# A change to a kernel

A Trainium2 kernel in raw Bass. Each change is traced through the code before it is run; then its result is given, and at the end why.

## The inputs

From the reference program:

~~~python
kernel_name = 'mk_perceiver_d1_seqx_r4_e09b77'
~~~

The reference program's inputs, by name, type and shape:

~~~text
x: float32 [16, 64, 512]
ctx_2048: float32 [16, 1601, 512]
L0_xattn_q_w: float32 [512, 512]
L0_xattn_q_b: float32 [512]
L0_xattn_k_w: float32 [512, 512]
L0_xattn_k_b: float32 [512]
L0_xattn_v_w: float32 [512, 512]
L0_xattn_v_b: float32 [512]
L0_xattn_k_img_w: float32 [512, 512]
L0_xattn_k_img_b: float32 [512]
L0_xattn_v_img_w: float32 [512, 512]
L0_xattn_v_img_b: float32 [512]
L0_xattn_o_w: float32 [512, 512]
L0_xattn_o_b: float32 [512]
L0_xattn_norm_q_w: float32 [512]
L0_xattn_norm_k_w: float32 [512]
L0_xattn_norm_k_img_w: float32 [512]
L0_attn_w_q: float32 [512, 512]
L0_attn_w_k: float32 [512, 512]
L0_attn_w_v: float32 [512, 512]
L0_attn_w_o: float32 [512, 512]
L0_ffn_SU_ug: float32 [512]
L0_ffn_SU_dp: float32 [2048]
L0_ffn_Wscale_ug: float32 [4096]
L0_ffn_Wscale_dp: float32 [512]
L0_ffn_W_up: float32 [2048, 512]
L0_ffn_W_gate: float32 [2048, 512]
L0_ffn_W_down: float32 [512, 2048]
~~~

## The kernel

This version passes the check below. Parts that the changes do not touch are left out, as marked.

~~~python
from contextlib import ExitStack
import concourse.bass as bass
from concourse import mybir
ALU = mybir.AluOpType
ACT = mybir.ActivationFunctionType
F32 = mybir.dt.float32
F32R = mybir.dt.float32r
BF16 = mybir.dt.bfloat16
AX_X = mybir.AxisListType.X
P = 128
D = 512
C = D // P
B = 16
L = 64
NT = B * L // P
T = B * L
HD = 32
NP = 8
# ... lines 19 to 21 left out
UNITS = TXT // TU + 1
TILES = 3
KEYS = TXT + IU
INTER = 2048
NF = INTER // P
RND = 12582912.0
SM_SCALE = float(HD) ** -0.5
class Count:
    def __init__(self, eng, sem):
        self.eng, self.sem, self.base, self.n = eng, sem, 0, 0
    def step(self, ins):
        ins.then_inc(self.sem, 1)
        self.n += 1
    def settle(self):
        self.eng.wait_ge(self.sem, self.base + self.n)
def wait_from(eng, sem, value):
    if isinstance(value, int) and value <= 0:
        return
    eng.wait_ge(sem, value)
def unit_shape(u):
    return (TU, TU // TILES, u * TU) if u < UNITS - 1 else (IU, IU // TILES, TXT)
def layernorm(dve, me, src, dst, stats, mv, rstd, src_done, var_done, rstd_done, dst_done=None):
    for t in range(NT):
        if src_done is not None:
            dve.wait_ge(src_done, t + 1)
        me.step(dve.bn_stats(stats[:, t, :], src[:, t, :]))
    me.settle()
    for t in range(NT):
        me.step(dve.bn_aggr(mv[:, t, :], stats[:, t, :]))
    me.settle()
    dve.tensor_scalar(rstd[:, :, 1], mv[:, :, 1], 1e-5, None, ALU.add).then_inc(var_done, 1)
    dve.wait_ge(rstd_done, 1)
    for t in range(NT):
        ins = dve.tensor_scalar(dst[:, t, :], src[:, t, :], mv[:, t, 0:1], rstd[:, t, 0:1], ALU.subtract, ALU.mult)
        if dst_done is None:
            me.step(ins)
        else:
            ins.then_inc(dst_done, 1)
def build_queries(nc, io, keep):
    with ExitStack() as ctx:
        def sb(name, shape, dt=F32):
            return ctx.enter_context(nc.sbuf_tensor(name, shape, dt))
        def ps(name):
            return ctx.enter_context(nc.psum_tensor(name, [P, 512], F32))
        def sem(name):
            return ctx.enter_context(nc.semaphore(name))
        x = sb("a_x", [P, NT, D])
        raw = sb("a_raw", [P, 2, C * D])
# ... lines 70 to 72 left out
        ident = sb("a_ident", [P, P])
        stats = sb("a_stats", [P, NT, 6])
        mv = sb("a_mv", [P, NT, 2])
        rstd = sb("a_rstd", [P, NT, 2])
        mhalf = sb("a_mhalf", [P, NT])
        xnT = sb("a_xnT", [P, 2, C, P])
        q = sb("a_q", [P, NT, D])
        junk = sb("a_junk", [P, D])
# ... lines 81 to 88 stand in the diff
        raw_in = [sem("a_raw_in0"), sem("a_raw_in1")]
        hi_done, lo_done = sem("a_hi_done"), sem("a_lo_done")
        dve_self, pool_self = sem("a_dve_self"), sem("a_pool_self")
        var_done, rstd_done, xn_done = sem("a_var_done"), sem("a_rstd_done"), sem("a_xn_done")
# ... lines 93 to 99 stand in the diff
            @block.sync
            def _(sp):
                sp.dma_start(x[:], io["x"]).then_inc(x_in, 16)
                sp.dma_start(ident[:], io["ident"]).then_inc(small_in, 16)
# ... lines 104 to 112 left out
                for c in range(C):
                    for half in range(2):
                        for v in range(2):
                            sp.wait_ge(qh_done, n + 1)
# ... lines 117 to 126 stand in the diff
                me.step(pool.memset(mhalf[:], -0.5))
                me.settle()
                pool.wait_ge(var_done, 1)
                pool.tensor_tensor(rstd[:, :, 0], rstd[:, :, 1], mhalf[:], ALU.pow).then_inc(rstd_done, 1)
                for n in range(4):
                    pool.wait_ge(hi_done, n + 1)
                    pool.tensor_tensor(keep["w_lo"][:, n, :], raw[:, n % 2, :],
                                       keep["w_hi"][:, n, :].bitcast(F32), ALU.subtract).then_inc(lo_done, 1)
                pool.wait_ge(ssq_done, 1)
                pool.tensor_tensor(rq[:, :, 0], rq[:, :, 1], mhalf[:], ALU.pow).then_inc(rq_done, 1)
            @block.scalar
            def _(act):
# ... lines 139 to 149 left out
                for c in range(C):
                    for half in range(2):
                        for v in range(2):
# ... lines 153 to 162 stand in the diff
            def _(dve):
                me = Count(dve, dve_self)
                dve.wait_ge(x_in, 16)
# ... lines 166 to 180 left out
                for t in range(NT):
                    dve.tensor_scalar(q[:, t, :], q[:, t, :], rq[:, t, 0:1], None, ALU.mult).then_inc(q_done, 1)
                dve.wait_ge(w_done, 1)
                n = 0
                for c in range(C):
# ... lines 186 to 193 stand in the diff
            def _(pe):
                pe.wait_ge(small_in, 48)
# ... lines 196 to 225 left out
def build_cross(nc, io, keep):
    w_hi = keep["w_hi"][:].rearrange("p w (c n) -> p w c n", c=C)
    w_lo = keep["w_lo"][:].rearrange("p w (c n) -> p w c n", c=C)
    with ExitStack() as ctx:
        def sb(name, shape, dt=F32):
            return ctx.enter_context(nc.sbuf_tensor(name, shape, dt))
        def ps(name):
            return ctx.enter_context(nc.psum_tensor(name, [P, 512], F32))
        def sem(name):
            return ctx.enter_context(nc.semaphore(name))
        raw = sb("b_raw", [P, C * TU])
        hi = [sb("b_hi0", [P, C * TU], F32R), sb("b_hi1", [P, C * TU], F32R)]
        lo = [sb("b_lo0", [P, C * TU], F32R), sb("b_lo1", [P, C * TU], F32R)]
# ... lines 239 to 251 left out
        ident = sb("b_ident", [P, P])
        ones = sb("b_ones", [P, P])
# ... lines 254 to 257 left out
        mhalf = sb("b_mhalf", [P, TILES])
# ... lines 259 to 268 left out
        o_ps = ps("b_o")
        const_in, ctx_in, q_in, o_out = sem("b_const_in"), sem("b_ctx_in"), sem("b_q_in"), sem("b_o_out")
        hi_done, lo_done, zeroed = sem("b_hi_done"), sem("b_lo_done"), sem("b_zeroed")
# ... lines 272 to 274 left out
        v_mm, v_done, s_mm, s_done = sem("b_v_mm"), sem("b_v_done"), sem("b_s_mm"), sem("b_s_done")
# ... lines 276 to 279 left out
        dve_self, pool_self = sem("b_dve_self"), sem("b_pool_self")
        TT = (UNITS - 1) * TILES
        GROUPS = [(p, t0, 4) for p in range(NP) for t0 in range(0, TT, 4)] + [(p, TT, TILES) for p in range(NP)]
        NG = len(GROUPS)
# ... lines 284 to 286 left out
        LATE = NP - C
        def copied(eng, b, n):
            if n in by_act:
                eng.wait_ge(pta_done, len(by_act) * b + by_act.index(n) + 1)
            else:
                eng.wait_ge(ptv_done, len(by_dve) * b + by_dve.index(n) + 1)
# ... lines 293 to 295 left out
        with nc.Block() as block:
# ... lines 297 to 314 left out
                def step(b, last=False):
                    for u in range(2, UNITS):
                        load(b, u)
                    if not last:
                        load(b + 1, 0)
                    load_q(b, 1)
                    if not last:
                        load(b + 1, 1)
                        load_q(b + 1, 0)
                    sp.wait_ge(oT_done, b + 1)
                    sp.nop(nofuse=True)
                    sp.dma_start(keep["o_spill"][:, :, bass.ds(b * L, L)],
                                 oT[:].rearrange("p (c n) -> p c n", c=C)).then_inc(o_out, 16)
# ... lines 328 to 337 left out
            def _(pool):
# ... lines 339 to 341 left out
                pool.memset(mhalf[:], -0.5).then_inc(zeroed, 1)
                pool.wait_ge(zeroed, 4)
# ... lines 344 to 353 stand in the diff
                def step(b, bb, last=False):
# ... lines 355 to 364 stand in the diff
                        for oc in (2, 3):
                            pool.wait_ge(pool_self, 3 * g + oc - 1)
                            pool.wait_ge(sq_done, C * g + oc + 1)
                            ins = pool.tensor_tensor(ssum[:, 0:n], ssum[:, 0:n], sq[:, oc % 2, 0:n], ALU.add)
# ... lines 369 to 374 stand in the diff
                    pool.wait_ge(ratio_done, b + 1)
                    pool.wait_ge(eimg_done, NP * (b + 1))
                    pool.tensor_tensor(S[:, :, TXT:TXT + IMG], S[:, :, TXT:TXT + IMG],
                                       ratio[:].unsqueeze(2).broadcast_to([P, NP, IMG]), ALU.mult).then_inc(pimg_done, 1)
# ... lines 379 to 388 left out
            def _(act):
                def keys(b, u, oc):
# ... lines 391 to 395 left out
                    nc.scalar.activation(kh[:, oc, 0:n], k_ps[oc % 2][:, 0:n], ACT.Identity,
                                         bias=bias).then_inc(kh_done, 1)
                    if oc >= 2:
                        act.wait_ge(pool_self, 3 * g + 1)
                    else:
# ... lines 401 to 406 stand in the diff
                                         accum_out=sums[:, v, p:p + 1]).then_inc(eimg_done if v else etxt_done, 1)
                def finish(b):
# ... lines 409 to 411 left out
                    for n in by_act:
                        p, t0, k = GROUPS[n]
                        m = tile_shape(t0)[0]
                        act.wait_ge(pt_mm, NG * b + n + 1)
                        act.wait_ge(pv_mm, NG * b + n - 1)
                        nc.scalar.copy(pt[n % 2][0:m, 0:k, :],
                                       pt_ps[n % 4][0:m, 0:k * P].rearrange("p (k n) -> p k n", k=k)).then_inc(pta_done, 1)
# ... lines 419 to 441 stand in the diff
            @block.vector
            def _(dve):
                def keys(b, u, oc):
# ... lines 445 to 543 left out
            def _(pe):
                def keys(b, u, slot):
# ... lines 546 to 551 left out
                    pe.wait_ge(lo_done, g + 1)
                    for oc in range(C):
                        if u:
                            scores(b, u - 1, oc)
# ... lines 556 to 563 stand in the diff
                            pe.matmul(out, w_hi[:, w, c, o], h[:, c, :], start=c == 0, stop=False)
# ... lines 565 to 567 left out
                def values(b, u, slot, t):
                    g = UNITS * b + u
                    n, m, _ = unit_shape(u)
                    h = hi[slot][:, 0:C * n].rearrange("p (c n) -> p c n", c=C)
                    l = lo[slot][:, 0:C * n].rearrange("p (c n) -> p c n", c=C)
# ... lines 573 to 580 stand in the diff
                        pe.matmul(out, h[:, c, k], w_hi[:, w, c, :], start=c == 0, stop=False)
                        pe.matmul(out, h[:, c, k], w_lo[:, w, c, :], start=False, stop=False)
                        last = pe.matmul(out, l[:, c, k], w_hi[:, w, c, :], start=False, stop=c == C - 1)
                    last.then_inc(v_mm, 1)
# ... lines 585 to 667 left out
def build_self(nc, io, keep):
    with ExitStack() as ctx:
        def sb(name, shape, dt=F32):
            return ctx.enter_context(nc.sbuf_tensor(name, shape, dt))
        def ps(name):
            return ctx.enter_context(nc.psum_tensor(name, [P, 512], F32))
        def sem(name):
            return ctx.enter_context(nc.semaphore(name))
        x = keep["x"]
        attnT = sb("c_attnT", [P, C, T])
        xn = sb("c_xn", [P, NT, D])
        qT = sb("c_qT", [P, C, T])
        kT = sb("c_kT", [P, C, T])
        V = sb("c_V", [P, NT, D])
        wo = sb("c_wo", [P, C, D])
# ... lines 683 to 689 stand in the diff
        wscale = sb("c_wscale", [P, 4])
        ident = sb("c_ident", [P, P])
        identb = sb("c_identb", [P, P], BF16)
        ones = sb("c_ones", [P, P])
        mask = sb("c_mask", [P, L])
        block4 = sb("c_block4", [P, 4])
        mhalf = sb("c_mhalf", [P, NT])
        stats = sb("c_stats", [P, NT, 6])
        mv = sb("c_mv", [P, NT, 2])
        rstd = sb("c_rstd", [P, NT, 2])
# ... lines 700 to 712 left out
        t_ps = [ps("c_t0"), ps("c_t1")]
# ... lines 714 to 722 stand in the diff
        xq_done, xqT_mm, xqT_done = sem("c_xq_done"), sem("c_xqT_mm"), sem("c_xqT_done")
        diag_done, row_mm, row_done = sem("c_diag_done"), sem("c_row_mm"), sem("c_row_done")
        qk_mm, qk_done, v_mm, v_done = sem("c_qk_mm"), sem("c_qk_done"), sem("c_v_mm"), sem("c_v_done")
        qd_done, s_mm, s_done = sem("c_qd_done"), sem("c_s_mm"), sem("c_s_done")
        shift_done, exp_done, p_done = sem("c_shift_done"), sem("c_exp_done"), sem("c_p_done")
# ... lines 728 to 739 stand in the diff
                if half == 0 and t >= 1:
                    act.wait_ge(pv_mm, t)
                src = t_ps[half][:, :].rearrange("p (h n) -> p h n", h=8)
                for bb in range(2):
                    rows = slice(bb * L, (bb + 1) * L)
                    nc.scalar.copy(ptb[rows, half * 8:half * 8 + 8, bb, :], src[rows]).then_inc(pt_done, 1)
            act.wait_ge(pv_mm, t + 1)
            nc.scalar.copy(xn[:, t, :], o_ps[t % 2][:, :]).then_inc(o_done, 1)
# ... lines 748 to 778 stand in the diff
                    if t >= 1:
                        pool.wait_ge(s_mm, 2 * t)
                    for bb in range(2):
                        at = t * P + bb * L
                        pool.tensor_tensor(qd[:, bb, :, :, :].rearrange("p c e (h n) -> p c (e h) n", h=2),
                                           qT[:, :, at:at + L].unsqueeze(2).broadcast_to([P, C, 4, L]),
                                           block4[:].unsqueeze(1).unsqueeze(3).broadcast_to([P, C, 4, L]),
                                           ALU.mult).then_inc(qd_done, 1)
            @block.scalar
            def _(act):
# ... lines 789 to 798 stand in the diff
                        nc.scalar.copy(xqT[:, :, t * P:(t + 1) * P],
                                       t_ps[t % 2][:, 0:256].bitcast(BF16).rearrange("p (c n) -> p c n", c=C)
# ... lines 801 to 814 left out
            def _(dve):
                me = Count(dve, dve_self)
                def quantise(src, w):
# ... lines 818 to 828 left out
                    for t in range(NT):
                        me.step(dve.tensor_scalar(src[:, t, :], src[:, t, :], xscale[:, 0, t:t + 1], RND, ALU.mult, ALU.add))
                        me.settle()
                        dve.tensor_scalar(xq[:, t, :], src[:, t, :], RND, None, ALU.subtract).then_inc(xq_done, 1)
                dve.wait_ge(const_in, N_CONST)
                me.step(dve.tensor_tensor(vbs[:], vb[:, 0, :], vb[:, 1, :], ALU.add))
                me.settle()
# ... lines 836 to 856 stand in the diff
                for t in range(NT):
# ... lines 858 to 887 left out
                def probs(t):
                    slot = t % 2
                    s = S[:, slot, :, :, :].rearrange("p a b n -> p (a b) n")
                    dve.wait_ge(exp_done, t + 1)
                    me.step(dve.tensor_reduce(ssum[:, slot, :], s, AX_X, ALU.add))
                    me.settle()
                    me.step(dve.reciprocal(ssum[:, slot, :], ssum[:, slot, :]))
                    me.settle()
                    dve.tensor_tensor(s, s, ssum[:, slot, :].unsqueeze(2).broadcast_to([P, 2 * NP, L]),
# ... lines 897 to 905 stand in the diff
                    dve.wait_ge(y_mm, t + 1)
                    dve.scalar_tensor_tensor(out=x[:, t, :], in0=m_ps[t % 2][:, :], scalar=dq[:, t:t + 1], in1=x[:, t, :],
                                             op0=ALU.mult, op1=ALU.add).then_inc(x2_done, 1)
            @block.tensor
            def _(pe):
# ... lines 911 to 924 stand in the diff
                        pe.wait_ge(xq_done, n0 + t + 1)
# ... lines 926 to 1002 left out
def build_down(nc, io, keep):
    with ExitStack() as ctx:
        def sb(name, shape, dt=F32):
            return ctx.enter_context(nc.sbuf_tensor(name, shape, dt))
        def sem(name):
            return ctx.enter_context(nc.semaphore(name))
# ... lines 1009 to 1021 stand in the diff
                eng.wait_ge(sum_done, stage)
                eng.wait_ge(diff_done, stage)
            src, dst = wd[stage % 2], wd[(stage + 1) % 2]
# ... lines 1025 to 1029 left out
            ins.then_inc(done, 1)
        with nc.Block() as block:
            @block.sync
# ... lines 1033 to 1080 stand in the diff
        def sb(name, shape, dt=F32):
            return ctx.enter_context(nc.sbuf_tensor(name, shape, dt))
        def sem(name):
            return ctx.enter_context(nc.semaphore(name))
        x = keep["x"]
        xn = sb("z_xn", [P, NT, D])
        z_hi = sb("z_hi", [P, C, T], F32R)
        z_lo = sb("z_lo", [P, C, T], F32R)
        ident = sb("z_ident", [P, P])
# ... lines 1090 to 1092 left out
        mhalf = sb("z_mhalf", [P, NT])
        stats = sb("z_stats", [P, NT, 6])
        mv = sb("z_mv", [P, NT, 2])
        rstd = sb("z_rstd", [P, NT, 2])
        t_ps = [ctx.enter_context(nc.psum_tensor(f"z_t{i}", [P, 512], F32)) for i in range(4)]
        m_ps = [ctx.enter_context(nc.psum_tensor(f"z_m{i}", [P, 512], F32)) for i in range(4)]
        const_in, hadr_done, dve_self, zeroed = sem("z_const_in"), sem("z_hadr_done"), sem("z_dve_self"), sem("z_zeroed")
        var_done, rstd_done, xn_done = sem("z_var_done"), sem("z_rstd_done"), sem("z_xn_done")
        zT_mm, zh_done, zl_done = sem("z_zT_mm"), sem("z_zh_done"), sem("z_zl_done")
        y_mm, yh_done, yl_done = sem("z_y_mm"), sem("z_yh_done"), sem("z_yl_done")
# ... lines 1103 to 1105 left out
            def _(sp):
                for name, t in (("ident", ident), ("had", had), ("su_ug_cols", su)):
                    sp.dma_start(t[:], io[name]).then_inc(const_in, 16)
            @block.gpsimd
            def _(pool):
                pool.memset(mhalf[:], -0.5).then_inc(zeroed, 1)
                pool.wait_ge(zeroed, 1)
                pool.wait_ge(var_done, 1)
                pool.tensor_tensor(rstd[:, :, 0], rstd[:, :, 1], mhalf[:], ALU.pow).then_inc(rstd_done, 1)
            @block.scalar
            def _(act):
                act.wait_ge(const_in, 48)
                nc.scalar.copy(hadr[:], had[:]).then_inc(hadr_done, 1)
                for n, (c, half) in enumerate(GROUPS):
                    act.wait_ge(zT_mm, n + 1)
                    nc.scalar.activation(z_hi[:, c, half * 512:(half + 1) * 512], t_ps[n % 4][:, :], ACT.Copy,
                                         scale=su[:, c:c + 1]).then_inc(zh_done, 1)
                for n, (c, half) in enumerate(GROUPS):
                    act.wait_ge(y_mm, n + 1)
                    nc.scalar.copy(keep["y_hi"][:, c, half * 512:(half + 1) * 512], m_ps[n % 4][:, :]).then_inc(yh_done, 1)
# ... lines 1126 to 1161 left out
def build_ffn(nc, io, keep, out):
    HALF = T // 2
    with ExitStack() as ctx:
        def sb(name, shape, dt=F32):
            return ctx.enter_context(nc.sbuf_tensor(name, shape, dt))
        def sem(name):
            return ctx.enter_context(nc.semaphore(name))
        x, y_hi, y_lo = keep["x"], keep["y_hi"], keep["y_lo"]
        wraw = [sb(f"f_wraw{i}", [P, 2 * C * P]) for i in range(2)]
        whi = [sb(f"f_whi{i}", [P, 2, C, P], F32R) for i in range(2)]
        wlo = [sb(f"f_wlo{i}", [P, 2, C, P], F32R) for i in range(2)]
        h = sb("f_h", [P, 2, HALF])
# ... lines 1174 to 1191 stand in the diff
            act.wait_ge(h_done, n + 1)
            if half:
                act.wait_ge(y_mm, 4)
            nc.scalar.copy(h_hi[:, f, :], h[:, n % 2, :]).then_inc(hhi_done, 1)
        with nc.Block() as block:
# ... lines 1197 to 1214 stand in the diff
                for n in range(2 * NF):
                    pool.wait_ge(w_in[n % 2], 16 * (n // 2 + 1))
                    if n >= 2:
                        pool.wait_ge(u_mm, n - 1)
                    pool.tensor_copy(whi[n % 2][:].rearrange("p a c n -> p (a c n)"), wraw[n % 2][:]).then_inc(whi_done, 1)
                    pool.wait_ge(whi_done, n + 1)
                    pool.tensor_tensor(wlo[n % 2][:].rearrange("p a c n -> p (a c n)"), wraw[n % 2][:],
                                       whi[n % 2][:].rearrange("p a c n -> p (a c n)").bitcast(F32),
                                       ALU.subtract).then_inc(wlo_done, 1)
            @block.scalar
            def _(act):
                act.wait_ge(scales_done, 1)
                for half in range(2):
                    for f in range(NF):
                        n = half * NF + f
                        act.wait_ge(g_mm, n + 1)
                        if n >= 2:
# ... lines 1232 to 1243 stand in the diff
                    n = half * NF + f
# ... lines 1245 to 1249 left out
                for half in range(2):
                    for f in range(NF):
# ... lines 1252 to 1254 left out
                        dve.scalar_tensor_tensor(out=h[:, n % 2, :], in0=u_ps[n % 2][:, :], scalar=scales[:, 0, f:f + 1],
# ... lines 1256 to 1266 stand in the diff
                for half in range(2):
                    cols = slice(half * HALF, (half + 1) * HALF)
                    for f in range(NF):
                        n = half * NF + f
                        pe.wait_ge(wlo_done, n + 1)
                        for which, bank, done, mm in ((1, g_ps, gate_done, g_mm), (0, u_ps, h_done, u_mm)):
                            if n >= 2:
                                pe.wait_ge(done, n - 1)
                            for c in range(C):
                                pe.matmul(bank[n % 2][:, :], whi[n % 2][:, which, c, :], y_hi[:, c, cols], start=c == 0, stop=False)
                                pe.matmul(bank[n % 2][:, :], whi[n % 2][:, which, c, :], y_lo[:, c, cols], start=False, stop=False)
                                last = pe.matmul(bank[n % 2][:, :], wlo[n % 2][:, which, c, :], y_hi[:, c, cols],
# ... lines 1279 to 1285 stand in the diff
                            pe.wait_ge(y_done, n - 1)
                        tok = slice(t * P, (t + 1) * P)
                        for f in range(NF):
                            pe.matmul(y_ps[n % 2][:, :], h_hi[:, f, tok], wd_hi[:, f, :], start=f == 0, stop=False)
                            pe.matmul(y_ps[n % 2][:, :], h_hi[:, f, tok], wd_lo[:, f, :], start=False, stop=False)
                            last = pe.matmul(y_ps[n % 2][:, :], h_lo[:, f, tok], wd_hi[:, f, :], start=False, stop=f == NF - 1)
                        last.then_inc(y_mm, 1)
# ... lines 1293 to 1299 stand in the diff
        keep["w_hi"] = ctx.enter_context(nc.sbuf_tensor("w_hi", [P, 4, C * D], F32R))
        keep["w_lo"] = ctx.enter_context(nc.sbuf_tensor("w_lo", [P, 4, C * D], F32R))
# ... lines 1302 to 1305 left out
    with ExitStack() as ctx:
        keep["x"] = ctx.enter_context(nc.sbuf_tensor("x", [P, NT, D], F32))
        build_self(nc, io, keep)
        keep["y_hi"] = ctx.enter_context(nc.sbuf_tensor("y_hi", [P, C, T], F32R))
        keep["y_lo"] = ctx.enter_context(nc.sbuf_tensor("y_lo", [P, C, T], F32R))
# ... lines 1311 to 1363 left out
    arrays, io = {}, {}
# ... lines 1365 to 1367 left out
        io[name] = nc.dram_tensor(f"in_{name}", a.shape, mybir.dt.from_np(a.dtype), kind="ExternalInput").ap()
# ... lines 1369 to 1373 left out
~~~

## The check

Each version is built for the chip and then run in the instruction-level simulator with its race detector on. The run must end, and the outputs must be finite and agree with the reference within bounds. A version can fail by a data race, a semaphore race, a deadlock, NaN or inf, wrong values, a read of memory that it has not written, or a refusal by the build. The simulator fills memory that was never written with NaN and refuses most reads of bytes that still belong to an earlier tile.

## Change 1, to the kernel above

~~~diff
--- before.py
+++ after.py
@@ -81,8 +81,8 @@
         ssq = sb("a_ssq", [P, NT])
         rq = sb("a_rq", [P, NT, 2])
         wqk = sb("a_wqk", [P, 2, C])
-        qh = sb("a_qh", [P, 2, 512], F32R)
-        ql = sb("a_ql", [P, 2, 512], F32R)
+        qh = sb("a_qh", [P, 4, 512], F32R)
+        ql = sb("a_ql", [P, 4, 512], F32R)
         t_ps = [ps("a_t0"), ps("a_t1")]
         q_ps = [ps("a_q0"), ps("a_q1")]
         x_in, small_in, wq_in = sem("a_x_in"), sem("a_small_in"), sem("a_wq_in")
@@ -93,7 +93,7 @@
         xT_mm, xT_done, q_mm = sem("a_xT_mm"), sem("a_xT_done"), sem("a_q_mm")
         ssq_done, rq_done, q_done = sem("a_ssq_done"), sem("a_rq_done"), sem("a_q_done")
         qT_mm, qh_done, ql_done = sem("a_qT_mm"), sem("a_qh_done"), sem("a_ql_done")
-        spilled = [sem("a_spilled0"), sem("a_spilled1")]
+        spilled = [sem(f"a_spilled{n}") for n in range(4)]
         w_done = sem("a_w_done")
         weights = ["k_w", "v_w", "k_img_w", "v_img_w"]
         with nc.Block() as block:
@@ -117,10 +117,10 @@
                             sp.wait_ge(ql_done, n + 1)
                             for part, src in enumerate((qh, ql)):
                                 sp.dma_start(keep["q_spill"][v, part, :, c, half * 512:(half + 1) * 512],
-                                             src[:, n % 2, :].bitcast(F32)).then_inc(spilled[n % 2], 16)
+                                             src[:, n % 4, :].bitcast(F32)).then_inc(spilled[n % 4], 16)
                             n += 1
                 for done in spilled:
-                    sp.wait_ge(done, 16 * n)
+                    sp.wait_ge(done, 8 * n)
             @block.gpsimd
             def _(pool):
                 me = Count(pool, pool_self)
@@ -153,10 +153,10 @@
                             act.wait_ge(qT_mm, n // 2 + 1)
                             if n % 2:
                                 act.wait_ge(ql_done, n)
-                            if n >= 2:
-                                act.wait_ge(spilled[n % 2], 32 * (n // 2))
-                                act.wait_ge(ql_done, n - 1)
-                            nc.scalar.activation(qh[:, n % 2, :], t_ps[(n // 2) % 2][:, :], ACT.Copy,
+                            if n >= 4:
+                                act.wait_ge(spilled[n % 4], 32 * (n // 4))
+                                act.wait_ge(ql_done, n - 3)
+                            nc.scalar.activation(qh[:, n % 4, :], t_ps[(n // 2) % 2][:, :], ACT.Copy,
                                                  scale=wqk[:, v, c:c + 1]).then_inc(qh_done, 1)
                             n += 1
             @block.vector
@@ -186,8 +186,8 @@
                     for half in range(2):
                         for v in range(2):
                             dve.wait_ge(qh_done, n + 1)
-                            dve.scalar_tensor_tensor(out=ql[:, n % 2, :], in0=t_ps[(n // 2) % 2][:, :],
-                                                     scalar=wqk[:, v, c:c + 1], in1=qh[:, n % 2, :].bitcast(F32),
+                            dve.scalar_tensor_tensor(out=ql[:, n % 4, :], in0=t_ps[(n // 2) % 2][:, :],
+                                                     scalar=wqk[:, v, c:c + 1], in1=qh[:, n % 4, :].bitcast(F32),
                                                      op0=ALU.mult, op1=ALU.subtract).then_inc(ql_done, 1)
                             n += 1
             @block.tensor
@@ -344,10 +344,6 @@
                 def split(b, u, slot):
                     g = UNITS * b + u
                     n = unit_shape(u)[0] * C
-                    pool.wait_ge(ctx_in, 16 * (g + 1))
-                    wait_from(pool, v_mm, TILES * (g - 1))
-                    pool.nop(nofuse=True)
-                    pool.tensor_copy(hi[slot][:, 0:n], raw[:, 0:n]).then_inc(hi_done, 1)
                     pool.wait_ge(hi_done, g + 1)
                     pool.tensor_tensor(lo[slot][:, 0:n], raw[:, 0:n], hi[slot][:, 0:n].bitcast(F32),
                                        ALU.subtract).then_inc(lo_done, 1)
@@ -355,10 +351,6 @@
                     for u in range(UNITS):
                         g = UNITS * b + u
                         n, m, _ = unit_shape(u)
-                        if u + 1 < UNITS:
-                            split(b, u + 1, (UNITS * bb + u + 1) % 2)
-                        elif not last:
-                            split(b + 1, 0, (UNITS * bb + u + 1) % 2)
                         pool.wait_ge(sq_done, C * g + 2)
                         wait_from(pool, norm_mm, g)
                         pool.tensor_tensor(ssum[:, 0:n], sq[:, 0, 0:n], sq[:, 1, 0:n], ALU.add).then_inc(pool_self, 1)
@@ -369,6 +361,10 @@
                             ins.then_inc(pool_self, 1)
                         if u == 0 and not (isinstance(b, int) and b == 0):
                             scale_img(b - 1)
+                        if u + 1 < UNITS:
+                            split(b, u + 1, (UNITS * bb + u + 1) % 2)
+                        elif not last:
+                            split(b + 1, 0, (UNITS * bb + u + 1) % 2)
                         pool.wait_ge(ms_done, g + 1)
                         pool.tensor_tensor(ms[0:m, 1, :], ms[0:m, 0, :], mhalf[0:m, :], ALU.pow).then_inc(r_done, 1)
                 def scale_img(b):
@@ -401,6 +397,12 @@
                         wait_from(act, pool_self, 3 * g)
                     nc.scalar.activation(sq[:, oc % 2, 0:n], k_ps[oc % 2][:, 0:n], ACT.Square,
                                          bias=bias).then_inc(sq_done, 1)
+                def high(b, u, slot):
+                    g = UNITS * b + u
+                    n = unit_shape(u)[0] * C
+                    act.wait_ge(ctx_in, 16 * (g + 1))
+                    wait_from(act, v_mm, TILES * (g - 1))
+                    nc.scalar.copy(hi[slot][:, 0:n], raw[:, 0:n]).then_inc(hi_done, 1)
                 def exp(b, v, p):
                     cols = slice(0, TXT) if v == 0 else slice(TXT, TXT + IMG)
                     nc.scalar.activation(S[:, p, cols], S[:, p, cols], ACT.Exp, bias=nm[:, v, p:p + 1],
@@ -419,23 +421,31 @@
                     act.wait_ge(rs_mm, b + 1)
                     wait_from(act, oT_done, b)
                     nc.scalar.copy(rs_b[:], n_ps[:, 0:C * L]).then_inc(rs_done, 1)
-                def step(b):
+                def step(b, bb, last=False):
                     first = isinstance(b, int) and b == 0
                     for u in range(UNITS):
                         for oc in range(C):
                             keys(b, u, oc)
                             if u == 0 and not first:
-                                exp(b - 1, 0, LATE + oc) if LATE + oc < NP else None
+                                exp(b - 1, 0, LATE + oc)
+                        if u + 1 < UNITS:
+                            high(b, u + 1, (UNITS * bb + u + 1) % 2)
+                        elif not last:
+                            high(b + 1, 0, (UNITS * bb + u + 1) % 2)
                         if u == 0 and not first:
                             finish(b - 1)
                     act.wait_ge(max_done, 2 * b + 1)
                     for p in range(LATE):
                         exp(b, 0, p)
                 act.wait_ge(const_in, 80)
-                step(0)
-                step(1)
-                with act.Fori(2, B) as b:
-                    step(b)
+                high(0, 0, 0)
+                step(0, 0)
+                step(1, 1)
+                with act.Fori(1, B // 2 - 1) as i:
+                    step(2 * i, 0)
+                    step(2 * i + 1, 1)
+                step(B - 2, 0)
+                step(B - 1, 1, last=True)
                 for p in range(LATE, NP):
                     exp(B - 1, 0, p)
                 finish(B - 1)
@@ -556,8 +566,6 @@
                         elif not (isinstance(b, int) and b == 0):
                             scores(b - 1, UNITS - 1, oc)
                         wait_from(pe, kl_done, C * g + oc - 1)
-                        if u == 0 and oc < 2 and not (isinstance(b, int) and b < 2):
-                            copied(pe, b - 2, NG - 2 + oc)
                         out = k_ps[oc % 2][:, 0:n]
                         o = slice(oc * P, (oc + 1) * P)
                         for c in range(C):
@@ -573,8 +581,6 @@
                     w = 2 * (u // (UNITS - 1)) + 1
                     bank = (TILES * u + t) % 2
                     wait_from(pe, v_done, TILES * g + (0 if u == 0 and t < 2 else t - 1))
-                    if u == 0 and t < 2 and not (isinstance(b, int) and b == 0):
-                        copied(pe, b - 1, NG - 4 + t)
                     out = v_ps[bank][0:m, :]
                     k = slice(t * m, (t + 1) * m)
                     for c in range(C):
@@ -683,7 +689,7 @@
         ob_row = sb("c_ob_row", [P, D])
         vb = sb("c_vb", [P, 2, C])
         vbs = sb("c_vbs", [P, C])
-        wraw = sb("c_wraw", [P, 2, C * D])
+        wraw = sb("c_wraw", [P, 4, C * D])
         wb = sb("c_wb", [P, 4, C, D], BF16)
         asum = sb("c_asum", [P, 4])
         wmean = sb("c_wmean", [P, 4])
@@ -714,9 +720,9 @@
         m_ps = [ps("c_m0"), ps("c_m1")]
         s_ps = [ps("c_s0"), ps("c_s1")]
         o_ps = [ps("c_o0"), ps("c_o1")]
-        const_in, attn_in = sem("c_const_in"), sem("c_attn_in")
-        w_in = [sem("c_w_in0"), sem("c_w_in1")]
-        dve_self, pool_self, act_self = sem("c_dve_self"), sem("c_pool_self"), sem("c_act_self")
+        const_in, attn_in, x_in = sem("c_const_in"), sem("c_attn_in"), sem("c_x_in")
+        w_in = [sem(f"c_w_in{n}") for n in range(4)]
+        dve_self, act_self, wround_done = sem("c_dve_self"), sem("c_act_self"), sem("c_wround_done")
         abs_done, mean_mm, wscale_done, wb_done = sem("c_abs_done"), sem("c_mean_mm"), sem("c_wscale_done"), sem("c_wb_done")
         vb_done, x1_mm, x1_done = sem("c_vb_done"), sem("c_x1_mm"), sem("c_x1_done")
         zeroed, var_done, rstd_done = sem("c_zeroed"), sem("c_var_done"), sem("c_rstd_done")
@@ -728,12 +734,9 @@
         pt_mm, pt_done, pv_mm, o_done = sem("c_pt_mm"), sem("c_pt_done"), sem("c_pv_mm"), sem("c_o_done")
         y_mm, x2_done = sem("c_y_mm"), sem("c_x2_done")
         bit_weights = ["w_q", "w_k", "w_v", "w_o"]
-        CONSTS = (("ident", ident), ("ones", ones), ("mask", mask), ("v_b_cols", vb), ("o_b_row", ob_row),
-                  ("block4", block4), ("o_w", wo), ("x", x))
+        CONSTS = (("v_b_cols", vb), ("o_w", wo), ("ident", ident), ("ones", ones), ("mask", mask), ("o_b_row", ob_row),
+                  ("block4", block4))
         N_CONST = 16 * len(CONSTS)
-        def norm(pool):
-            pool.wait_ge(var_done, 1)
-            pool.tensor_tensor(rstd[:, :, 0], rstd[:, :, 1], mhalf[:], ALU.pow).then_inc(rstd_done, 1)
         def spread(act, t):
             for half in range(2):
                 act.wait_ge(pt_mm, 2 * t + half + 1)
@@ -748,31 +751,22 @@
         with nc.Block() as block:
             @block.sync
             def _(sp):
+                sp.dma_start(attnT[:], keep["o_spill"]).then_inc(attn_in, 16)
                 for name, t in CONSTS:
                     sp.dma_start(t[:], io[name]).then_inc(const_in, 16)
-                sp.dma_start(attnT[:], keep["o_spill"]).then_inc(attn_in, 16)
-                for n, name in enumerate(bit_weights):
-                    if n >= 2:
-                        sp.wait_ge(wb_done, n - 1)
-                    sp.dma_start(wraw[:, n % 2, :], io[name]).then_inc(w_in[n % 2], 16)
+                for n, name in enumerate(bit_weights[:2]):
+                    sp.dma_start(wraw[:, n, :], io[name]).then_inc(w_in[n], 16)
+                sp.dma_start(x[:], io["x"]).then_inc(x_in, 16)
+                for n, name in enumerate(bit_weights[2:], 2):
+                    sp.dma_start(wraw[:, n, :], io[name]).then_inc(w_in[n], 16)
             @block.gpsimd
             def _(pool):
-                me = Count(pool, pool_self)
                 pool.memset(mhalf[:], -0.5).then_inc(zeroed, 1)
                 pool.memset(ptb[:], 0.0).then_inc(zeroed, 1)
                 pool.wait_ge(zeroed, 2)
                 pool.wait_ge(const_in, N_CONST)
-                for n in range(4):
-                    pool.wait_ge(wscale_done, n // 2 + 1)
-                    w = wraw[:, n % 2, :]
-                    me.step(pool.tensor_scalar(w, w, wscale[:, n:n + 1], RND, ALU.mult, ALU.add))
-                    me.settle()
-                    me.step(pool.tensor_scalar(w, w, RND, 1.0, ALU.subtract, ALU.min))
-                    me.settle()
-                    pool.tensor_scalar(wb[:, n, :, :].rearrange("p c n -> p (c n)"), w, -1.0, None,
-                                       ALU.max).then_inc(wb_done, 1)
-                    if n == 0:
-                        norm(pool)
+                pool.wait_ge(var_done, 1)
+                pool.tensor_tensor(rstd[:, :, 0], rstd[:, :, 1], mhalf[:], ALU.pow).then_inc(rstd_done, 1)
                 for t in range(NT):
                     if t == 0:
                         pool.wait_ge(qk_done, 4 * C)
@@ -789,10 +783,14 @@
                 act.wait_ge(const_in, N_CONST)
                 nc.scalar.copy(identb[:], ident[:]).then_inc(act_self, 1)
                 for n in range(4):
-                    act.wait_ge(w_in[n % 2], 16 * (n // 2 + 1))
+                    act.wait_ge(w_in[n], 16)
                     free = xn[:, 4 * n:4 * n + 4, :] if n < 2 else kT[:, 2 * n - 4:2 * n - 2, :]
-                    junk = free.rearrange("p t n -> p (t n)")
-                    nc.scalar.activation(junk, wraw[:, n % 2, :], ACT.Abs, accum_out=asum[:, n:n + 1]).then_inc(abs_done, 1)
+                    nc.scalar.activation(free.rearrange("p t n -> p (t n)"), wraw[:, n, :], ACT.Abs,
+                                         accum_out=asum[:, n:n + 1]).then_inc(abs_done, 1)
+                for n in range(4):
+                    act.wait_ge(wscale_done, n // 2 + 1)
+                    nc.scalar.activation(wraw[:, n, :], wraw[:, n, :], ACT.Copy, scale=wscale[:, n:n + 1],
+                                         bias=RND).then_inc(wround_done, 1)
                 def transposed(n0):
                     for t in range(NT):
                         act.wait_ge(xqT_mm, n0 + t + 1)
@@ -836,21 +834,28 @@
                 dve.wait_ge(attn_in, 16)
                 for c in range(C):
                     dve.tensor_scalar(attnT[:, c, :], attnT[:, c, :], vbs[:, c:c + 1], None, ALU.add).then_inc(vb_done, 1)
-                for t in range(NT):
-                    me.step(dve.tensor_tensor(x[:, t, :], x[:, t, :], ob_row[:], ALU.add))
-                me.settle()
-                for t in range(NT):
-                    dve.wait_ge(x1_mm, t + 1)
-                    dve.tensor_tensor(x[:, t, :], m_ps[t % 2][:, :], x[:, t, :], ALU.add).then_inc(x1_done, 1)
                 for half in range(2):
                     dve.wait_ge(mean_mm, half + 1)
                     ws = slice(2 * half, 2 * half + 2)
                     me.step(dve.tensor_scalar(wmean[:, ws], o_ps[half][:, 0:2], 1.0 / (D * D), 1e-5, ALU.mult, ALU.max))
                     me.settle()
                     dve.reciprocal(wscale[:, ws], wmean[:, ws]).then_inc(wscale_done, 1)
-                    if half == 0:
-                        layernorm(dve, me, x, xn, stats, mv, rstd, x1_done, var_done, rstd_done)
+                dve.wait_ge(x_in, 16)
+                for t in range(NT):
+                    me.step(dve.tensor_tensor(x[:, t, :], x[:, t, :], ob_row[:], ALU.add))
+                me.settle()
+                for t in range(NT):
+                    dve.wait_ge(x1_mm, t + 1)
+                    dve.tensor_tensor(x[:, t, :], m_ps[t % 2][:, :], x[:, t, :], ALU.add).then_inc(x1_done, 1)
+                    if t % 2:
+                        n = t // 2
+                        dve.wait_ge(wround_done, n + 1)
+                        me.step(dve.tensor_scalar(wraw[:, n, :], wraw[:, n, :], RND, 1.0, ALU.subtract, ALU.min))
                         me.settle()
+                        dve.tensor_scalar(wb[:, n, :, :].rearrange("p c n -> p (c n)"), wraw[:, n, :], -1.0, None,
+                                          ALU.max).then_inc(wb_done, 1)
+                layernorm(dve, me, x, xn, stats, mv, rstd, x1_done, var_done, rstd_done)
+                me.settle()
                 me.step(dve.scalar_tensor_tensor(out=qk_scale[:], in0=wmean[:, 0:1], scalar=SM_SCALE, in1=wmean[:, 1:2],
                                                  op0=ALU.mult, op1=ALU.mult))
                 quantise(xn, 2)
@@ -897,9 +902,7 @@
                                       ALU.mult).then_inc(p_done, 1)
                 for t in range(NT):
                     scores(t)
-                    if t >= 1:
-                        probs(t - 1)
-                probs(NT - 1)
+                    probs(t)
                 dve.wait_ge(o_done, NT)
                 quantise(xn, 3)
                 for t in range(NT):
@@ -911,14 +914,16 @@
                 pe.wait_ge(const_in, N_CONST)
                 pe.wait_ge(vb_done, C)
                 for t in range(NT):
+                    if t in (2, 4):
+                        half = t // 2 - 1
+                        pe.wait_ge(abs_done, 2 * half + 2)
+                        pe.matmul(o_ps[half][:, 0:2], ones[:], asum[:, 2 * half:2 * half + 2], start=True,
+                                  stop=True).then_inc(mean_mm, 1)
                     if t >= 2:
                         pe.wait_ge(x1_done, t - 1)
                     for c in range(C):
                         last = pe.matmul(m_ps[t % 2][:, :], attnT[:, c, t * P:(t + 1) * P], wo[:, c, :], start=c == 0, stop=c == C - 1)
                     last.then_inc(x1_mm, 1)
-                for half in range(2):
-                    pe.wait_ge(abs_done, 2 * half + 2)
-                    pe.matmul(o_ps[half][:, 0:2], ones[:], asum[:, 2 * half:2 * half + 2], start=True, stop=True).then_inc(mean_mm, 1)
                 def turn(n0):
                     pe.wait_ge(act_self, 1)
                     for t in range(NT):
@@ -1009,13 +1014,12 @@
         wd = [sb("h_wd0", [P, NF, D]), sb("h_wd1", [P, NF, D])]
         had = sb("h_had", [P, 2, P])
         sud = sb("h_sud", [P, NF])
-        hi = [sb("h_hi0", [P, D], F32R), sb("h_hi1", [P, D], F32R)]
-        lo = [sb("h_lo0", [P, D], F32R), sb("h_lo1", [P, D], F32R)]
+        wt = sb("h_wt", [P, NF, D])
+        wsd = sb("h_wsd", [P, D])
         m_ps = [ctx.enter_context(nc.psum_tensor(f"h_m{i}", [P, 512], F32)) for i in range(2)]
         const_in, wd_in, sud_done = sem("h_const_in"), sem("h_wd_in"), sem("h_sud_done")
         sum_done, diff_done = sem("h_sum_done"), sem("h_diff_done")
-        wd_mm, hi_done, lo_done = sem("h_wd_mm"), sem("h_hi_done"), sem("h_lo_done")
-        spilled = [sem("h_spilled0"), sem("h_spilled1")]
+        wd_mm, wt_done, spilled = sem("h_wd_mm"), sem("h_wt_done"), sem("h_spilled")
         STAGES = NF.bit_length() - 1
         def butterfly(eng, stage, op, done):
             if stage:
@@ -1033,48 +1037,37 @@
             def _(sp):
                 sp.dma_start(had[:], io["had"]).then_inc(const_in, 16)
                 sp.dma_start(sud[:], io["su_dp_cols"]).then_inc(const_in, 16)
+                sp.dma_start(wsd[:], io["ws_dp_row"]).then_inc(const_in, 16)
                 sp.dma_start(wd[0][:], io["w_down"]).then_inc(wd_in, 16)
-                for f in range(NF):
-                    sp.wait_ge(hi_done, f + 1)
-                    sp.wait_ge(lo_done, f + 1)
-                    for part, src in enumerate((hi, lo)):
-                        sp.dma_start(keep["wd_spill"][part, :, f, :], src[f % 2][:].bitcast(F32)).then_inc(spilled[f % 2], 16)
-                for done in spilled:
-                    sp.wait_ge(done, 16 * NF)
+                for f in range(0, NF, 4):
+                    sp.wait_ge(wt_done, f + 4)
+                    sp.dma_start(keep["wd_spill"][:, f:f + 4, :], wt[:, f:f + 4, :]).then_inc(spilled, 16)
+                sp.wait_ge(spilled, 16 * (NF // 4))
             @block.gpsimd
             def _(pool):
                 pool.wait_ge(wd_in, 16)
                 for s in range(STAGES):
                     butterfly(pool, s, ALU.subtract, diff_done)
-            @block.scalar
-            def _(act):
-                act.wait_ge(sud_done, 1)
-                for f in range(NF):
-                    act.wait_ge(wd_mm, f + 1)
-                    if f >= 2:
-                        act.wait_ge(spilled[f % 2], 32 * (f // 2))
-                        act.wait_ge(lo_done, f - 1)
-                    nc.scalar.activation(hi[f % 2][:], m_ps[f % 2][:, :], ACT.Copy, scale=sud[:, f:f + 1]).then_inc(hi_done, 1)
             @block.vector
             def _(dve):
-                dve.wait_ge(const_in, 32)
+                dve.wait_ge(const_in, 48)
                 dve.tensor_scalar(sud[:], sud[:], float(INTER) ** -0.5, None, ALU.mult).then_inc(sud_done, 1)
                 dve.wait_ge(wd_in, 16)
                 for s in range(STAGES):
                     butterfly(dve, s, ALU.add, sum_done)
                 dve.wait_ge(sud_done, 1)
                 for f in range(NF):
-                    dve.wait_ge(hi_done, f + 1)
-                    dve.scalar_tensor_tensor(out=lo[f % 2][:], in0=m_ps[f % 2][:, :], scalar=sud[:, f:f + 1],
-                                             in1=hi[f % 2][:].bitcast(F32), op0=ALU.mult, op1=ALU.subtract).then_inc(lo_done, 1)
+                    dve.wait_ge(wd_mm, f + 1)
+                    dve.scalar_tensor_tensor(out=wt[:, f, :], in0=m_ps[f % 2][:, :], scalar=sud[:, f:f + 1], in1=wsd[:],
+                                             op0=ALU.mult, op1=ALU.mult).then_inc(wt_done, 1)
             @block.tensor
             def _(pe):
-                pe.wait_ge(const_in, 32)
+                pe.wait_ge(const_in, 48)
                 pe.wait_ge(sum_done, STAGES)
                 pe.wait_ge(diff_done, STAGES)
                 for f in range(NF):
                     if f >= 2:
-                        pe.wait_ge(lo_done, f - 1)
+                        pe.wait_ge(wt_done, f - 1)
                     pe.matmul(m_ps[f % 2][:, :], had[:, 0, :], wd[STAGES % 2][:, f, :], start=True, stop=True).then_inc(wd_mm, 1)
 def build_transform(nc, io, keep):
     with ExitStack() as ctx:
@@ -1174,18 +1167,19 @@
         h_hi = sb("f_h_hi", [P, NF, HALF], F32R)
         h_lo = sb("f_h_lo", [P, NF, HALF], F32R)
         scales = sb("f_scales", [P, 2, NF])
-        wsd = sb("f_wsd", [P, D])
         g_ps = [ctx.enter_context(nc.psum_tensor(f"f_g{i}", [P, 512], F32)) for i in range(2)]
         u_ps = [ctx.enter_context(nc.psum_tensor(f"f_u{i}", [P, 512], F32)) for i in range(2)]
         y_ps = [ctx.enter_context(nc.psum_tensor(f"f_y{i}", [P, 512], F32)) for i in range(2)]
         wd_hi = sb("f_wd_hi", [P, NF, D], F32R)
         wd_lo = sb("f_wd_lo", [P, NF, D], F32R)
+        wdraw = sb("f_wdraw", [P, D])
         wd_in = sem("f_wd_in")
+        wdhi_done, wdlo_done = sem("f_wdhi_done"), sem("f_wdlo_done")
         const_in, scales_done = sem("f_const_in"), sem("f_scales_done")
         w_in = [sem("f_w_in0"), sem("f_w_in1")]
         whi_done, wlo_done, g_mm, u_mm = sem("f_whi_done"), sem("f_wlo_done"), sem("f_g_mm"), sem("f_u_mm")
         gate_done, h_done, hhi_done, hlo_done = sem("f_gate_done"), sem("f_h_done"), sem("f_hhi_done"), sem("f_hlo_done")
-        y_mm, dve_self, y_done, stored = sem("f_y_mm"), sem("f_dve_self"), sem("f_y_done"), sem("f_stored")
+        y_mm, y_done, stored = sem("f_y_mm"), sem("f_y_done"), sem("f_stored")
         out_t = out.rearrange("b l d -> (b l) d").rearrange("(t p) d -> p t d", p=P)
         def high(act, half, f):
             n = half * NF + f
@@ -1197,18 +1191,21 @@
             @block.sync
             def _(sp):
                 sp.dma_start(scales[:], io["ws_ug_cols"]).then_inc(const_in, 16)
-                sp.dma_start(wsd[:], io["ws_dp_row"]).then_inc(const_in, 16)
-                for part, dst in enumerate((wd_hi, wd_lo)):
-                    sp.dma_start(dst[:].bitcast(F32), keep["wd_spill"][part]).then_inc(wd_in, 16)
-                for half in range(2):
-                    for f in range(NF):
-                        n = half * NF + f
-                        if n >= 2:
-                            sp.wait_ge(wlo_done, n - 1)
-                        sp.dma_start(wraw[n % 2][:], io["w_up_gate"][f]).then_inc(w_in[n % 2], 16)
-                    for t in range(4 * half, 4 * half + 4):
-                        sp.wait_ge(y_done, t + 1)
-                        sp.dma_start(out_t[:, t, :], x[:, t, :]).then_inc(stored, 16)
+                for n in range(2 * NF):
+                    if n >= 2:
+                        sp.wait_ge(wlo_done, n - 1)
+                    sp.dma_start(wraw[n % 2][:], io["w_up_gate"][n % NF]).then_inc(w_in[n % 2], 16)
+                    if n < NF:
+                        if n >= 1:
+                            sp.wait_ge(wdlo_done, n)
+                        sp.dma_start(wdraw[:], keep["wd_spill"][:, n, :]).then_inc(wd_in, 16)
+                    if n == NF + 2:
+                        for t in range(4):
+                            sp.wait_ge(y_done, t + 1)
+                            sp.dma_start(out_t[:, t, :], x[:, t, :]).then_inc(stored, 16)
+                for t in range(4, NT):
+                    sp.wait_ge(y_done, t + 1)
+                    sp.dma_start(out_t[:, t, :], x[:, t, :]).then_inc(stored, 16)
                 sp.wait_ge(stored, 16 * NT)
             @block.gpsimd
             def _(pool):
@@ -1232,12 +1229,15 @@
                             act.wait_ge(hlo_done, n - 1)
                         nc.scalar.activation(h[:, n % 2, :], g_ps[n % 2][:, :], ACT.Silu, scale=scales[:, 1, f:f + 1]
                                              ).then_inc(gate_done, 1)
-                        if n >= 1 and f >= 1:
+                        if f >= 1:
                             high(act, half, f - 1)
+                        if half == 0:
+                            act.wait_ge(wd_in, 16 * (f + 1))
+                            nc.scalar.copy(wd_hi[:, f, :], wdraw[:]).then_inc(wdhi_done, 1)
                     high(act, half, NF - 1)
             @block.vector
             def _(dve):
-                dve.wait_ge(const_in, 32)
+                dve.wait_ge(const_in, 16)
                 dve.tensor_scalar(scales[:], scales[:], float(D) ** -0.5, None, ALU.mult).then_inc(scales_done, 1)
                 dve.wait_ge(scales_done, 1)
                 def low(half, f):
@@ -1256,11 +1256,13 @@
                                                  in1=h[:, n % 2, :], op0=ALU.mult, op1=ALU.mult).then_inc(h_done, 1)
                         if f >= 1:
                             low(half, f - 1)
+                        if half == 0:
+                            dve.wait_ge(wdhi_done, f + 1)
+                            dve.tensor_tensor(wd_lo[:, f, :], wdraw[:], wd_hi[:, f, :].bitcast(F32),
+                                              ALU.subtract).then_inc(wdlo_done, 1)
                     low(half, NF - 1)
                     for t in range(4 * half, 4 * half + 4):
                         dve.wait_ge(y_mm, t + 1)
-                        dve.tensor_tensor(y_ps[t % 2][:, :], y_ps[t % 2][:, :], wsd[:], ALU.mult).then_inc(dve_self, 1)
-                        dve.wait_ge(dve_self, t + 1)
                         dve.tensor_tensor(x[:, t, :], y_ps[t % 2][:, :], x[:, t, :], ALU.add).then_inc(y_done, 1)
             @block.tensor
             def _(pe):
@@ -1279,7 +1281,7 @@
                                                  start=False, stop=c == C - 1)
                             last.then_inc(mm, 1)
                     pe.wait_ge(hlo_done, (half + 1) * NF)
-                    pe.wait_ge(wd_in, 32)
+                    pe.wait_ge(wdlo_done, NF)
                     for t in range(4):
                         n = 4 * half + t
                         if n >= 2:
@@ -1293,7 +1295,7 @@
 def build(nc, io, out, until=None):
     def dram(name, shape):
         return nc.dram_tensor(name, shape, F32, kind="Internal").ap()
-    keep = {"q_spill": dram("q_spill", [2, 2, P, C, T]), "wd_spill": dram("wd_spill", [2, P, NF, D]),
+    keep = {"q_spill": dram("q_spill", [2, 2, P, C, T]), "wd_spill": dram("wd_spill", [P, NF, D]),
             "o_spill": out if until == "cross" else dram("o_spill", [P, C, T])}
     build_down(nc, io, keep)
     with ExitStack() as ctx:
~~~

### Trace

1. Hunks in order.
- build_queries: `qh`, `ql` go from 2 to 4 slots, `spilled` becomes four semaphores, and the SP, ACT and DVE indices become `n % 4`.
- build_cross: the `hi` copy moves from Pool to ACT (`high`). `split` keeps only the subtraction and runs after the `ssum` additions and `scale_img`. ACT's loop is unrolled by two with slot arguments. Two `copied(pe, ...)` waits go, on `k_ps` and `v_ps`.
- build_self: `wraw` has four slots with four `w_in`, and `x` loads on its own `x_in`. `pool_self` and `norm` go. Rounding of the weights is split over ACT (`wround_done`) and DVE (`wb_done`). The DVE mean/scale loop moves ahead of the `x1` loop, the PE mean matmuls move into the `x1` loop at t = 2 and 4, and `probs(t)` directly follows `scores(t)`.
- build_down: ACT's part goes. DVE writes `wt` with `wsd` folded in, and one `spilled` semaphore is used.
- build_ffn: `wdraw` is loaded slice by slice and split by ACT and DVE under `wdhi_done` and `wdlo_done`. The multiply by `wsd` goes, and the first four stores move to n = NF + 2.
- build: `wd_spill` loses its part axis.

2. build_queries. Does a slot get reused too early? n runs 0 to 15. At n = 4, ACT waits `spilled[0]` >= 32, which is both DMAs of n = 0, and `ql_done` >= 1, which is DVE's read of `qh` slot 0. At n = 15 it waits `spilled[3]` >= 96, three uses, and `ql_done` >= 12, the read of n = 11. DVE's write of `ql` follows `qh_done`, so it inherits the spill wait. The final wait is 8 * 16 = 128 = 4 uses * 32. Each semaphore has only one use outstanding when it is waited on, so early increments of a later DMA cannot fill the count.

3. build_queries, PSUM. Can ACT and DVE read one bank at once? For odd n the kept `act.wait_ge(ql_done, n)` has DVE finished with n-1 in the same bank. For even n, DVE may still be on n-1, which lies in the other bank. That closes the question for these two engines. PE's refill of `t_ps` is in left-out lines.

4. build_cross, `hi`. ACT writes `hi[slot]` after `ctx_in` 16(g+1) and `v_mm` TILES*(g-1), meaning that values through unit g-2, the slot's former user, are finished. Pool's old read of that slot preceded `lo_done`, which PE waited for before those matmuls, so it is ordered too. Pool's `lo` write waits `hi_done` g+1 and inherits all this. `raw` is read by both engines before `lo_done`; the reload wait on SP is not printed.

5. build_cross, order. Is there a cycle between ACT and Pool? In step b at u = 0, ACT runs keys, `high(b, 1)`, then `finish(b-1)`. Pool runs `ssum`, `scale_img(b-1)`, which needs `eimg_done`, then `split(b, 1)`. `high(b, 1)` waits only on `ctx_in` and on values through unit UNITS*b - 1, so it does not wait on Pool's split of that unit, and ACT reaches `finish`. No cycle appears in the printed lines. The ACT loop covers b = 0, 1, then 2 to 13 for i = 1 to 6, then 14 and 15, with `last` only at 15; slots match Pool's formula.

6. The removed `copied` waits guarded banks that appear to be shared with `pt_ps`. Whether PE's PV code already waits for the same copies lies in left-out lines 585 to 667, so nothing is concluded from it.

7. build_self, constants. `x` is no longer in `CONSTS`, and N_CONST shrinks by its own formula to 112. DVE waits `x_in` 16 before its first `x` access. `attnT` is still guarded by `attn_in`. Each weight has its own `w_in[n]` and slot, so the wait of 16 is right. The growth of `wraw` is 16 KiB per partition; the total cannot be formed because lines 700 to 712 are left out.

8. build_self, means against `x1`. The PE program for t = 0 and 1 has no `x1_done` wait: it fills `m_ps[0]` and `m_ps[1]` and brings `x1_mm` to 2. At t = 2 it enters `if t in (2, 4)`, half = 0, waits `abs_done` >= 2, and issues the first mean matmul, so `mean_mm` becomes 1. It then reaches `if t >= 2: pe.wait_ge(x1_done, t - 1)`, which is `x1_done` >= 1. The second mean matmul is at t = 4, behind this wait and behind `x1_done` >= 2 at t = 3.

9. DVE in the same stretch: after `vb_done` it enters `for half in range(2): dve.wait_ge(mean_mm, half + 1)`. Half 0 passes with `mean_mm` = 1 and gives `wscale_done` 1. Half 1 needs `mean_mm` >= 2. Only after this loop do `dve.wait_ge(x_in, 16)` and the loop that does `.then_inc(x1_done, 1)` come.
So PE at t = 2 waits for `x1_done` 1, which DVE gives only after `mean_mm` 2, which PE gives only at t = 4. Could anything else raise either count? Both semaphores are local to build_self. The printed producers are the single PE mean matmul and the single DVE add; the DVE and PE code around both loops is printed contiguously. Each engine executes its own waits in program order, so neither can skip ahead.
In the earlier version PE ran all `x1` matmuls first and the means after, while DVE ran the `x1` loop before its mean loop, which matched.

10. Do others break the cycle? ACT reaches `abs_done` 4, then waits `wscale_done` 1, rounds slots 0 and 1, and stops at `wscale_done` 2, which is DVE's half 1. Pool stops at `var_done`. SP has only loads. All remain stuck, whatever the timing.

11. build_down. `wt` has its own slice for each f. PE waits `wt_done` f-1 before refilling bank f % 2, where f-2 was the reader. SP waits `wt_done` f+4 for each group of four, and the final count is 16 * 4 = 64. `const_in` rises to 48 for three loads. DVE reads one PSUM tensor and one SBUF tensor, which is legal. This ends sound.

12. build_ffn. For n < NF, SP reloads `wdraw` after `wdlo_done` n, which follows ACT's read through `wdhi_done`. `wd_in` counts 16(f+1) with one DMA in flight. PE waits `wdlo_done` NF before the down matmuls, and that covers `wd_hi` too. SP's waits for `y_done` 1 to 4 come after the load for n = NF + 2 has been issued, so the first half's down projection can finish. No fault is seen, though this stage is not reached.

13. Weighing. The stages before build_self show no printed fault; their remaining risk is in unprinted lines and in the space total. The cycle of steps 8 to 10 is certain on every schedule: PE at `x1_done` >= 1 against DVE at `mean_mm` >= 2. The forecast is that the run gets into build_self and hangs there.

Verdict before the run: it deadlocks (chance of passing: 3 in 100).

### Result

The version deadlocked.

~~~text
DeadlockException: Deadlock detected!
simulate(): machine quiescent with 74 timeline(s) still parked — deadlock:
  core 0 I-10545: parked on SemWait { wait: SyncWait { sync_type: semaphore, id: 97, ant_name: Some("barrier_Pool_Activation_PE_DVE_SP_release"), wait_mode: sem_ge_imm, wait_value: Some(1), wait_reg: None }, receive_overhead_ns: 0 }
  core 0 I-9281: parked on SemWait { wait: SyncWait { sync_type: semaphore, id: 189, ant_name: Some("c_var_done"), wait_mode: sem_ge_imm, wait_value: Some(1), wait_reg: None }, receive_overhead_ns: 35 }
  core 0 I-9323: parked on SemWait { wait: SyncWait { sync_type: semaphore, id: 183, ant_name: Some("c_wscale_done"), wait_mode: sem_ge_imm, wait_value: Some(2), wait_reg: None }, receive_overhead_ns: 8 }
[cut]
~~~

## Trying a fix

Steps 8 to 10 found this fault. The message's `c_wscale_done` wait for 2 is ACT's, and `c_var_done` for 1 is Pool's, both behind that cycle. A repair must issue both mean matmuls before PE's first `x1_done` wait, leaving the DVE order as changed.

~~~diff
--- before.py
+++ after.py
@@ -915,6 +915,6 @@
                 pe.wait_ge(vb_done, C)
                 for t in range(NT):
-                    if t in (2, 4):
-                        half = t // 2 - 1
+                    if t in (1, 2):
+                        half = t - 1
                         pe.wait_ge(abs_done, 2 * half + 2)
                         pe.matmul(o_ps[half][:, 0:2], ones[:], asum[:, 2 * half:2 * half + 2], start=True,
~~~

Now `mean_mm` reaches 2 before PE waits for `x1_done` 1. The matmul at t = 2 needs `abs_done` 4, which rests only on loads that SP issues unconditionally, so DVE passes both halves and ACT can round all four slots. No count or space total changes. The remaining risk is a fault the hang hid: the `probs(t)` order, later reuse of banks behind left-out lines, or the unreached FFN stage. The printed waits there look consistent. Chance of passing: 84 in 100.

The patched version passed the check.

The run confirms that both means before the first `x1_done` wait end the hang; it was not run on a chip. This cures the fault and keeps both moves. It moves two waits earlier: PE's t = 1 now also waits for `abs_done` 2, and its t = 2 and 3 for `abs_done` 4. The sentence that begins "A repair must" holds only while the DVE order stays as changed: with the PE order of change 1, DVE could instead take half 1 inside its `x1` loop, after the adds of t = 0 and 1 have given the `x1_done` 2 that PE needs to reach t = 4.

## Why change 1 failed

The deciding rule is from the code: each engine meets its own waits in program order, so two engines that each wait for an increment standing behind the other's wait never move. Before the change both engines put the `x1` loop ahead of the means. The Trainium skill's page on debugging hangs lists an unsatisfiable set of semaphore waits as a cause of hangs, so a chip would hang too (not run).

The trace in hindsight. Steps 8 to 10 decided it, and they hold. Step 9 found the cycle, and step 10 named where ACT and Pool stop.

Recounted: 16 uses in build_queries with waits of 32 to 96 and a total of 128; `N_CONST` 112; 16 KiB more `wraw`; `spilled` 64; b from 2 to 13 in ACT's loop.

Steps 3, 4, 6 and 7 left points to unprinted lines: the `t_ps` refill, the `raw` reload, the dropped `copied` waits and the space total. The patched version keeps those changes and passes, so the check raises none of them; on the chip they are not run.

To carry over. When an increment, or the wait for it, is moved past other waits or increments in an engine's program, walk the engines on both sides trip by trip and compare which wait each meets first with which increments the other has already given.
